# Layer 0 near path: the per-window edge counts move from VectorE to a ScalarE pass over the one-hot matrix

A Trainium2 kernel in raw Bass, reviewed for correctness before it was run.

## The reference

~~~python
import numpy as np
import jax
import jax.numpy as jnp
def _softmax(x, axis=-1):
    return jax.nn.softmax(x, axis=axis)
def _gelu(x):
    return jax.nn.gelu(x, approximate=True)
def _silu(x):
    return jax.nn.silu(x)
def _sigmoid(x):
    return jax.nn.sigmoid(x)
def _layernorm(x, axis=-1, eps=1e-05):
    m = jnp.mean(x, axis=axis, keepdims=True)
    v = jnp.var(x, axis=axis, keepdims=True)
    return (x - m) / jnp.sqrt(v + eps)
def _scatter_add(tgt, idx, src, axis=0):
    return tgt.at[idx].add(src)
def _segment_sum(src, seg, n):
    return jax.ops.segment_sum(src, seg, n)
kernel_name = 'mk_gnn_resnorm_d4_gnn_r8_fdc012'
def setup_inputs(seed: int=0):
    np.random.seed(seed)
    _w = jnp.asarray
    def _rec_inputs():
        import jax
        import jax.numpy as jnp
        _gk = jax.random.key(seed)
        x = -8.776e-05 + 1 * jax.random.normal(jax.random.fold_in(_gk, 1), (6250, 256), jnp.float32)
        _s = jax.random.randint(jax.random.fold_in(_gk, 2), (50000,), 0, 6250, jnp.int32)
        _d = jax.random.randint(jax.random.fold_in(_gk, 3), (50000,), 0, 6250, jnp.int32)
        _loop = jnp.arange(6250, dtype=jnp.int32)
        src = jnp.concatenate([_s, _d, _loop])
        dst = jnp.concatenate([_d, _s, _loop])
        _o = jnp.argsort(dst, stable=True)
        src = src[_o]
        dst = dst[_o]
        edge_attr_20 = jax.random.uniform(jax.random.fold_in(_gk, 11), (106250, 20), jnp.float32, 0.0, 1)
        edge_attr_64 = 0.000151818 + 1.00006 * jax.random.normal(jax.random.fold_in(_gk, 12), (106250, 64), jnp.float32)
        edge_weight = jax.random.uniform(jax.random.fold_in(_gk, 14), (106250,), jnp.float32, 0.0, 4.99999)
        return (x, src, dst, edge_attr_20, edge_attr_64, edge_weight)
    x, src, dst, edge_attr_20, edge_attr_64, edge_weight = _rec_inputs()
    def _L0_gnn_setup():
        import jax, jax.numpy as jnp
        import numpy as np
        H = 256
        R = 64
        N = 2500
        E = 40000
        CUTOFF_LO = 0.0
        CUTOFF_UP = 5.0
        LN_EPS = 1e-05
        def _layernorm(x, g, b):
            mu = jnp.mean(x, axis=-1, keepdims=True)
            var = jnp.var(x, axis=-1, keepdims=True)
            return (x - mu) * jax.lax.rsqrt(var + LN_EPS) * g + b
        def _cosine_cutoff(r):
            c = 0.5 * (jnp.cos(r * (jnp.pi / CUTOFF_UP)) + 1.0)
            return c * (r < CUTOFF_UP).astype(r.dtype)
        key = jax.random.key(seed)
        ks = jax.random.split(key, 16)
        def xavier(k, shape):
            fan_in, fan_out = (shape[1], shape[0])
            lim = np.sqrt(6.0 / (fan_in + fan_out))
            return jax.random.uniform(k, shape, jnp.float32, -lim, lim)
        x = jax.random.normal(ks[0], (N, H), jnp.float32)
        edge_index = jax.random.randint(ks[1], (2, E), 0, N, jnp.int64)
        edge_weight = jax.random.uniform(ks[2], (E,), jnp.float32, 0.0, CUTOFF_UP)
        edge_attr = jax.random.normal(ks[3], (E, R), jnp.float32)
        return {'x': x, 'edge_index': edge_index, 'edge_weight': edge_weight, 'edge_attr': edge_attr, 'ln_g': jnp.ones((H,), jnp.float32), 'ln_b': jnp.zeros((H,), jnp.float32), 'Wq': xavier(ks[4], (H, H)), 'bq': jnp.zeros((H,), jnp.float32), 'Wk': xavier(ks[5], (H, H)), 'bk': jnp.zeros((H,), jnp.float32), 'Wv': xavier(ks[6], (H, H)), 'bv': jnp.zeros((H,), jnp.float32), 'Wo': xavier(ks[7], (H, H)), 'bo': jnp.zeros((H,), jnp.float32), 'Wdk': xavier(ks[8], (H, R)), 'bdk': jnp.zeros((H,), jnp.float32), 'Wdv': xavier(ks[9], (H, R)), 'bdv': jnp.zeros((H,), jnp.float32)}
    _L0_gnn_all = _L0_gnn_setup()
    _L0_gnn_in = {k: v for k, v in _L0_gnn_all.items() if k in ('ln_g', 'ln_b', 'Wq', 'bq', 'Wk', 'bk', 'Wv', 'bv', 'Wo', 'bo', 'Wdk', 'bdk', 'Wdv', 'bdv')}
    del _L0_gnn_all
    def _L1_gnn_setup():
        import jax, jax.numpy as jnp
        import numpy as np
        N, E, HDIM, NG = (1250, 40000, 256, 20)
        BN_EPS = 1e-05
        key = jax.random.key(seed)
        ks = jax.random.split(key, 12)
        inp = {'x': jax.random.normal(ks[0], (N, HDIM), dtype=jnp.float32), 'rbf': jax.random.uniform(ks[1], (E, NG), dtype=jnp.float32), 'ei': jax.random.randint(ks[2], (2, E), 0, N, dtype=jnp.int64), 'Wf1': jax.random.normal(ks[3], (NG, HDIM), dtype=jnp.float32) / np.sqrt(NG), 'bf1': jnp.zeros((HDIM,), dtype=jnp.float32), 'Wf2': jax.random.normal(ks[4], (HDIM, HDIM), dtype=jnp.float32) / np.sqrt(HDIM), 'bf2': jnp.zeros((HDIM,), dtype=jnp.float32), 'Wu1': jax.random.normal(ks[5], (HDIM, HDIM), dtype=jnp.float32) / np.sqrt(HDIM), 'bu1': jnp.zeros((HDIM,), dtype=jnp.float32), 'Wu2': jax.random.normal(ks[6], (HDIM, HDIM), dtype=jnp.float32) / np.sqrt(HDIM), 'bu2': jnp.zeros((HDIM,), dtype=jnp.float32), 'gamma': jnp.ones((HDIM,), dtype=jnp.float32), 'beta': jnp.zeros((HDIM,), dtype=jnp.float32)}
        return inp
    _L1_gnn_all = _L1_gnn_setup()
    _L1_gnn_in = {k: v for k, v in _L1_gnn_all.items() if k in ('Wf1', 'bf1', 'Wf2', 'bf2', 'Wu1', 'bu1', 'Wu2', 'bu2', 'gamma', 'beta')}
    del _L1_gnn_all
    def _L2_gnn_setup():
        import jax, jax.numpy as jnp
        import numpy as np
        N_NODES = 12500
        N_EDGES = 400000
        D_IN = 256
        D_OUT = 256
        key = jax.random.key(seed)
        k1, k2, k3, k4 = jax.random.split(key, 4)
        x = jax.random.normal(k1, (N_NODES, D_IN), dtype=jnp.float32)
        edge_index = jax.random.randint(k2, (2, N_EDGES), 0, N_NODES, dtype=jnp.int64)
        limit = np.sqrt(6.0 / (D_IN + D_OUT)).astype(np.float32)
        W = jax.random.uniform(k3, (D_IN, D_OUT), dtype=jnp.float32, minval=-limit, maxval=limit)
        b = jnp.zeros((D_OUT,), dtype=jnp.float32)
        return {'x': x, 'edge_index': edge_index, 'W': W, 'b': b}
    _L2_gnn_all = _L2_gnn_setup()
    _L2_gnn_in = {k: v for k, v in _L2_gnn_all.items() if k in ('W', 'b')}
    del _L2_gnn_all
    def _L3_gnn_setup():
        import jax, jax.numpy as jnp
        import numpy as np
        N_NODES = 6250
        N_EDGES = 200000
        IN_DIM, OUT_DIM, N_HEADS = (256, 64, 4)
        EPS = 1e-12
        key = jax.random.key(seed)
        k1, k2, k3, k4, k5 = jax.random.split(key, 5)
        h = jax.random.normal(k1, (N_NODES, IN_DIM), dtype=jnp.float32)
        edge_index = jax.random.randint(k2, (2, N_EDGES), 0, N_NODES, dtype=jnp.int32)
        W = jax.random.normal(k3, (IN_DIM, OUT_DIM), dtype=jnp.float32) * 0.05
        Wl = jax.random.normal(k4, (N_HEADS, OUT_DIM), dtype=jnp.float32) * 0.05
        Wr = jax.random.normal(k5, (N_HEADS, OUT_DIM), dtype=jnp.float32) * 0.05
        b = jnp.zeros((OUT_DIM,), dtype=jnp.float32)
        return {'h': h, 'W': W, 'Wl': Wl, 'Wr': Wr, 'b': b, 'edge_index': edge_index}
    _L3_gnn_all = _L3_gnn_setup()
    _L3_gnn_in = {k: v for k, v in _L3_gnn_all.items() if k in ('W', 'Wl', 'Wr', 'b')}
    del _L3_gnn_all
    return {'x': x, 'src': src, 'dst': dst, 'edge_attr_20': edge_attr_20, 'edge_attr_64': edge_attr_64, 'edge_weight': edge_weight, 'L0_gnn_ln_g': _L0_gnn_in['ln_g'], 'L0_gnn_ln_b': _L0_gnn_in['ln_b'], 'L0_gnn_Wq': _L0_gnn_in['Wq'], 'L0_gnn_bq': _L0_gnn_in['bq'], 'L0_gnn_Wk': _L0_gnn_in['Wk'], 'L0_gnn_bk': _L0_gnn_in['bk'], 'L0_gnn_Wv': _L0_gnn_in['Wv'], 'L0_gnn_bv': _L0_gnn_in['bv'], 'L0_gnn_Wo': _L0_gnn_in['Wo'], 'L0_gnn_bo': _L0_gnn_in['bo'], 'L0_gnn_Wdk': _L0_gnn_in['Wdk'], 'L0_gnn_bdk': _L0_gnn_in['bdk'], 'L0_gnn_Wdv': _L0_gnn_in['Wdv'], 'L0_gnn_bdv': _L0_gnn_in['bdv'], 'L1_gnn_Wf1': _L1_gnn_in['Wf1'], 'L1_gnn_bf1': _L1_gnn_in['bf1'], 'L1_gnn_Wf2': _L1_gnn_in['Wf2'], 'L1_gnn_bf2': _L1_gnn_in['bf2'], 'L1_gnn_Wu1': _L1_gnn_in['Wu1'], 'L1_gnn_bu1': _L1_gnn_in['bu1'], 'L1_gnn_Wu2': _L1_gnn_in['Wu2'], 'L1_gnn_bu2': _L1_gnn_in['bu2'], 'L1_gnn_gamma': _L1_gnn_in['gamma'], 'L1_gnn_beta': _L1_gnn_in['beta'], 'L2_gnn_W': _L2_gnn_in['W'], 'L2_gnn_b': _L2_gnn_in['b'], 'L3_gnn_W': _L3_gnn_in['W'], 'L3_gnn_Wl': _L3_gnn_in['Wl'], 'L3_gnn_Wr': _L3_gnn_in['Wr'], 'L3_gnn_b': _L3_gnn_in['b']}
def reference(x, src, dst, edge_attr_20, edge_attr_64, edge_weight, L0_gnn_ln_g, L0_gnn_ln_b, L0_gnn_Wq, L0_gnn_bq, L0_gnn_Wk, L0_gnn_bk, L0_gnn_Wv, L0_gnn_bv, L0_gnn_Wo, L0_gnn_bo, L0_gnn_Wdk, L0_gnn_bdk, L0_gnn_Wdv, L0_gnn_bdv, L1_gnn_Wf1, L1_gnn_bf1, L1_gnn_Wf2, L1_gnn_bf2, L1_gnn_Wu1, L1_gnn_bu1, L1_gnn_Wu2, L1_gnn_bu2, L1_gnn_gamma, L1_gnn_beta, L2_gnn_W, L2_gnn_b, L3_gnn_W, L3_gnn_Wl, L3_gnn_Wr, L3_gnn_b):
    import jax
    import jax.numpy as jnp
    def _L0_gnn_ref(x, edge_index, edge_weight, edge_attr, ln_g, ln_b, Wq, bq, Wk, bk, Wv, bv, Wo, bo, Wdk, bdk, Wdv, bdv):
        import jax, jax.numpy as jnp
        import numpy as np
        H = 256
        R = 64
        N = 2500
        E = 40000
        CUTOFF_LO = 0.0
        CUTOFF_UP = 5.0
        LN_EPS = 1e-05
        def _layernorm(x, g, b):
            mu = jnp.mean(x, axis=-1, keepdims=True)
            var = jnp.var(x, axis=-1, keepdims=True)
            return (x - mu) * jax.lax.rsqrt(var + LN_EPS) * g + b
        def _cosine_cutoff(r):
            c = 0.5 * (jnp.cos(r * (jnp.pi / CUTOFF_UP)) + 1.0)
            return c * (r < CUTOFF_UP).astype(r.dtype)
        src = edge_index[0]
        dst = edge_index[1]
        x_norm = _layernorm(x, ln_g, ln_b)
        q = x_norm @ Wq.T + bq
        k = x_norm @ Wk.T + bk
        v = x_norm @ Wv.T + bv
        dk = jax.nn.silu(edge_attr @ Wdk.T + bdk)
        dv = jax.nn.silu(edge_attr @ Wdv.T + bdv)
        q_i = q[dst]
        k_j = k[src]
        v_j = v[src]
        attn = jnp.sum(q_i * k_j * dk, axis=1)
        attn = jax.nn.silu(attn) * _cosine_cutoff(edge_weight)
        msg = v_j * dv * attn[:, None]
        agg = jax.ops.segment_sum(msg, dst, num_segments=x.shape[0])
        out = agg @ Wo.T + bo
        return x + out
    def _L1_gnn_ref(x, rbf, Wf1, bf1, Wf2, bf2, Wu1, bu1, Wu2, bu2, gamma, beta, ei):
        import jax, jax.numpy as jnp
        import numpy as np
        N, E, HDIM, NG = (1250, 40000, 256, 20)
        BN_EPS = 1e-05
        row, col = (ei[0], ei[1])
        filt = jax.nn.silu(rbf @ Wf1 + bf1) @ Wf2 + bf2
        msg = x[col] * filt
        agg = jax.ops.segment_sum(msg, row, num_segments=x.shape[0])
        h = jax.nn.silu(agg @ Wu1 + bu1) @ Wu2 + bu2
        mean = jnp.mean(h, axis=0)
        var = jnp.mean(jnp.square(h - mean), axis=0)
        bn = gamma * (h - mean) * jax.lax.rsqrt(var + BN_EPS) + beta
        return x + bn
    def _L2_gnn_ref(x, edge_index, W, b):
        import jax, jax.numpy as jnp
        import numpy as np
        N_NODES = 12500
        N_EDGES = 400000
        D_IN = 256
        D_OUT = 256
        N = x.shape[0]
        h = x @ W
        loop = jnp.arange(N, dtype=edge_index.dtype)
        src = jnp.concatenate([edge_index[0], loop])
        dst = jnp.concatenate([edge_index[1], loop])
        deg = jax.ops.segment_sum(jnp.ones(dst.shape, dtype=h.dtype), dst, num_segments=N)
        dinv = jnp.where(deg > 0, jax.lax.rsqrt(deg), 0.0)
        norm = dinv[src] * dinv[dst]
        out = jax.ops.segment_sum(norm[:, None] * h[src], dst, num_segments=N) + b
        return jax.nn.leaky_relu(out, negative_slope=0.2)
    def _L3_gnn_ref(h, W, Wl, Wr, b, edge_index):
        import jax, jax.numpy as jnp
        import numpy as np
        N_NODES = 6250
        N_EDGES = 200000
        IN_DIM, OUT_DIM, N_HEADS = (256, 64, 4)
        EPS = 1e-12
        N = h.shape[0]
        H = Wl.shape[0]
        x = h @ W
        el = x @ Wl.T
        er = x @ Wr.T
        src, dst = (edge_index[0], edge_index[1])
        e = el[src] + er[dst]
        e = jnp.exp(jax.nn.leaky_relu(e, negative_slope=0.2))
        rowsum = jax.ops.segment_sum(e, src, num_segments=N)
        w = e / jnp.maximum(rowsum, EPS)[src]
        heads = [jax.ops.segment_sum(w[:, hd:hd + 1] * x[dst], src, num_segments=N) for hd in range(H)]
        out = jnp.stack(heads, axis=1)
        out = jax.nn.elu(out + b)
        return out.reshape(N, H * x.shape[1])
    edge_index = jnp.stack([src, dst])
    x = _layernorm(x + _L0_gnn_ref(x, edge_index, edge_weight, edge_attr_64, L0_gnn_ln_g, L0_gnn_ln_b, L0_gnn_Wq, L0_gnn_bq, L0_gnn_Wk, L0_gnn_bk, L0_gnn_Wv, L0_gnn_bv, L0_gnn_Wo, L0_gnn_bo, L0_gnn_Wdk, L0_gnn_bdk, L0_gnn_Wdv, L0_gnn_bdv), axis=-1)
    x = _layernorm(x + _L1_gnn_ref(x, edge_attr_20, L1_gnn_Wf1, L1_gnn_bf1, L1_gnn_Wf2, L1_gnn_bf2, L1_gnn_Wu1, L1_gnn_bu1, L1_gnn_Wu2, L1_gnn_bu2, L1_gnn_gamma, L1_gnn_beta, edge_index), axis=-1)
    x = _layernorm(x + _L2_gnn_ref(x, edge_index, L2_gnn_W, L2_gnn_b), axis=-1)
    x = _layernorm(x + _L3_gnn_ref(x, L3_gnn_W, L3_gnn_Wl, L3_gnn_Wr, L3_gnn_b, edge_index), axis=-1)
    return x
_drawn_inputs = setup_inputs
def setup_inputs(seed=0):
    import zlib
    import numpy as np
    out = dict(_drawn_inputs(seed))
    spreads = {'L0_gnn_ln_g': (1.0, 0.2),
     'L0_gnn_ln_b': (0.0, 0.1),
     'L0_gnn_bq': (0.0, 0.1),
     'L0_gnn_bk': (0.0, 0.1),
     'L0_gnn_bv': (0.0, 0.1),
     'L0_gnn_bo': (0.0, 0.1),
     'L0_gnn_bdk': (0.0, 0.1),
     'L0_gnn_bdv': (0.0, 0.1),
     'L1_gnn_bf1': (0.0, 0.1),
     'L1_gnn_bf2': (0.0, 0.1),
     'L1_gnn_bu1': (0.0, 0.379),
     'L1_gnn_bu2': (0.0, 0.8),
     'L1_gnn_gamma': (1.0, 0.2),
     'L1_gnn_beta': (0.0, 0.1),
     'L2_gnn_b': (0.0, 0.1),
     'L3_gnn_b': (0.0, 0.1)}
    factors = {'L3_gnn_Wl': 3.73}
    for name, (base, spread) in spreads.items():
        noise = np.random.default_rng([zlib.crc32(name.encode()), seed]).standard_normal(out[name].shape)
        drawn = base * np.exp(spread * noise) if base else spread * noise
        out[name] = jnp.asarray(drawn.astype(out[name].dtype))
    for name, factor in factors.items():
        out[name] = (out[name] * factor).astype(out[name].dtype)
    return out
~~~

## The kernel before

This version passed the check below.

Parts that the change does not touch are left out, as marked.

~~~python
import numpy as np
import concourse.bass as bass
from concourse import mybir
from contextlib import ExitStack
F32 = mybir.dt.float32
F32R = mybir.dt.float32r
I32 = mybir.dt.int32
BF16 = mybir.dt.bfloat16
ALU = mybir.AluOpType
ACT = mybir.ActivationFunctionType
AX = mybir.AxisListType
P = 128
N = 6250
E = 106250
H = 256
R64 = 64
R20 = 20
R20P = 32
B2R = 2 * R20P + 1
HEADS = 4
DOUT = 64
XR = DOUT + HEADS
PAY = HEADS * DOUT + HEADS
NT = -(-N // P) + 1
NP = NT * P
TRASH = NP - P
ET = 832
EP = ET * P
G = 8
NG = ET // G
NB = 5
KACC = 4
K3 = 8
ZROWS = -(-NP // (NG // 4))
ZROWS += -ZROWS % P
LN_EPS = 1e-5
TWO_PI = 2.0 * np.pi
ROUND = 12582912.0
# ... lines 39 to 41 left out
class Phase:
# ... lines 43 to 53 left out
    def sb(self, name, shape, dt=F32):
        return self.ctx.enter_context(self.nc.sbuf_tensor(f"{self.name}_{name}", shape, dt))
    def ps(self, name, shape, dt=F32):
        return self.ctx.enter_context(self.nc.psum_tensor(f"{self.name}_{name}", shape, dt))
    def sem(self, name):
        self.used.append(self.nc.alloc_semaphore(f"{self.name}_{name}"))
# ... lines 60 to 95 left out
def gnn_kernel(nc, A, out):
    ctx = ExitStack()
    with ctx, nc.allow_non_contiguous_dma(reason="small tables of weights and indices"):
        def dram(name, shape, dt=F32):
            return nc.dram_tensor(name, shape, dt, kind="Internal").ap()
        def keep(name, shape, dt=F32):
            return ctx.enter_context(nc.sbuf_tensor(name, shape, dt))
        T = Tables()
# ... lines 104 to 166 left out
def edge_indices(nc, A, T):
    with Phase(nc, "ix") as ph:
# ... lines 169 to 225 left out
        def _(pe):
# ... lines 227 to 230 left out
            pe.wait_ge(s_far, 2)
            nc.tensor.matmul(ps_far[:], ones[:], count[:], start=True, stop=True).then_inc(s_flag, 1)
        @block.vector
        def _(dve):
# ... lines 235 to 257 left out
            dve.wait_ge(s_const, 11)
            nc.vector.tensor_scalar(T.window[:], ps_base[:], T.iota_col[:], None, ALU.add).then_inc(s_win, 1)
            nc.vector.tensor_copy(T.base[:], ps_base[0:1, :]).then_inc(s_win, 1)
            dst_g = T.dst_f[:].rearrange("p (g u) -> p g u", u=G)
# ... lines 262 to 267 left out
            for k in range(2):
                nc.vector.reduce_sum(count[:, k:k + 1], beyond[:, k, :], axis=AX.X).then_inc(s_far, 1)
            dve.wait_ge(s_sin, 1)
            dve.wait_ge(s_turn, 5)
            nc.vector.scalar_tensor_tensor(T.cut[:], T.cut[:], 1.0, inside[:], ALU.add, ALU.mult).then_inc(s_turn, 1)
            dve.wait_ge(s_flag, 1)
            nc.vector.reduce_sum(count[0:1, 0:1], ps_far[0:1, :], axis=AX.X).then_inc(s_flag, 1)
            dve.wait_ge(s_flag, 2)
            nc.vector.tensor_copy(T.far[:], count[0:1, 0:1])
def edge_indices_far(nc, A, T):
    with Phase(nc, "fx") as ph:
# ... lines 279 to 325 left out
        def _(dve):
            def far():
# ... lines 328 to 336 left out
                with dve.Fori(0, NG) as g:
# ... lines 338 to 341 left out
                    for k in range(2):
                        for u in range(G):
                            nc.vector.scalar_tensor_tensor(same[:, k, u, :], rows[k][:, u, :], cols[:, k, u:u + 1],
                                                           T.earlier[:], ALU.is_equal, ALU.mult,
                                                           accum_out=count[:, k, u:u + 1]).then_inc(s_same, 1)
                    dve.wait_ge(s_same, (g + 1) * 2 * G)
                    for k in range(2):
# ... lines 349 to 352 left out
                    for u in range(G):
                        nc.vector.tensor_scalar(hot_lo[:, u, :], T.iota_row[:], cols[:, 2, u:u + 1], None,
                                                ALU.is_equal)
                        nc.vector.tensor_scalar(hot_hi[:, u, :], T.iota_row[:, 0:NT], cols[:, 3, u:u + 1], None,
                                                ALU.is_equal).then_inc(s_hot, 1)
                    dve.wait_ge(s_hot, (g + 1) * G)
                    dve.wait_ge(s_count, (g + 1) * 2)
# ... lines 360 to 372 left out
def node_qkv(nc, A, ident, tiles, q_tab, qs_tab, kv_tab, zeros, accs):
    IT = NT // NB
    with Phase(nc, "qkv") as ph:
# ... lines 376 to 389 left out
        (s_w, s_xfree, s_stats, s_var, s_sqrt, s_rinv, s_norm, s_t, s_xT, s_m, s_y, s_hi, s_lo, s_st, s_yfree, s_go,
         s_zero) = (ph.sem(n) for n in ("w", "xfree", "stats", "var", "sqrt", "rinv", "norm", "t", "xT", "m", "y",
                                        "hi", "lo", "st", "yfree", "go", "zero"))
        block = ph.block()
# ... lines 394 to 470 left out
        def _(act):
            act.sem_inc(s_xT, 2)
            act.wait_ge(s_w, 16 * 8)
            def high(it, h, u):
                act.wait_ge(s_y, it * NB + u + 3)
                nc.scalar.activation(ys[:, h, u, 0, :], y[:, h, u, 0:H], ACT.Copy).then_inc(s_hi, 1)
            def step(it, b, h, last):
                if not last:
# ... lines 479 to 512 left out
def edge_layer0(nc, A, T):
    with Phase(nc, "e0") as ph:
# ... lines 515 to 531 left out
        ps_m = ph.ps("ps_m", [P, 2, 512])
        s_w, s_one = ph.sem("w"), ph.sem("one")
        s_ld = ph.sems("ld", 2)
        s_ldfree = ph.sem("ldfree")
        s_ge = ph.sems("ge", G)
        s_gfree = ph.sem("gfree")
        s_go = ph.sem("go")
        s_dl, s_si, s_cols, s_qk, s_raw, s_vd = (ph.sem(n) for n in ("dl", "si", "cols", "qk", "raw", "vd"))
        s_rs, s_att, s_same, s_sum, s_msg = (ph.sem(n) for n in ("rs", "att", "same", "sum", "msg"))
        s_add = ph.sem("add")
        def far_sp(sp):
            with sp.Fori(0, NG // 2) as b:
# ... lines 544 to 588 left out
        def far_act(act):
            nc.scalar.activation(msg[:, :, H:H + 1], T.zeros[:, None, 0:1].to_broadcast([P, 2, 1]), ACT.Copy)
            act.sem_inc(s_msg, 2)
            with act.Fori(0, NG) as g:
                for u in range(G):
                    act.wait_ge(s_dl, g * G + u + 1)
                    nc.scalar.activation(ps_d[:, u % 2, :], ps_d[:, u % 2, :], ACT.Silu).then_inc(s_si, 1)
                act.wait_ge(s_raw, (g + 1) * G)
                nc.scalar.activation(att[:, 0, :], raw[:], ACT.Silu).then_inc(s_rs, 1)
                for u in range(G):
                    act.wait_ge(s_sum, g * G + u + 1)
                    act.wait_ge(s_add, g * G * 16 + max(u, 1) * 16)
                    nc.scalar.activation(msg[:, u % 2, 0:H], ps_m[:, u % 2, 0:H], ACT.Copy).then_inc(s_msg, 1)
        def far_dve(dve):
            dve.sem_inc(s_gfree, G)
            dve.sem_inc(s_vd, 2)
            with dve.Fori(0, NG // 2) as b:
                for h in range(2):
                    g = b * 2 + h
                    nc.vector.tensor_copy(cols[:, 0, :], T.dst_f[:, ds(g * G, G)]).then_inc(s_cols, 1)
                    nc.vector.tensor_copy(cols[:, 1, :], T.cut[:, ds(g * G, G)]).then_inc(s_cols, 1)
                    for u in range(G):
                        n = g * G + u
                        dve.wait_ge(s_ge[u], (g + 1) * 32)
                        nc.vector.tensor_tensor(qk[:, u % 2, :], q[:, u, :], kv[:, u, 0:H], ALU.mult).then_inc(s_qk, 1)
                        dve.wait_ge(s_si, n + 1)
                        nc.vector.tensor_tensor(vd[:, u, :], kv[:, u, H:2 * H], ps_d[:, u % 2, H:2 * H],
                                                ALU.mult).then_inc(s_gfree, 1)
                        dve.wait_ge(s_qk, n + 1)
                        nc.vector.tensor_tensor_reduce(out=junk[:, u, :], in0=qk[:, u % 2, :], in1=ps_d[:, u % 2, 0:H],
                                                       scale=1.0, scalar=0.0, op0=ALU.mult, op1=ALU.add,
                                                       accum_out=raw[:, u:u + 1]).then_inc(s_raw, 1)
                        dve.wait_ge(s_raw, n + 1)
                        dve.sem_inc(s_vd, 1)
                    dve.wait_ge(s_rs, g + 1)
                    dve.wait_ge(s_cols, (g + 1) * 2)
                    nc.vector.tensor_tensor(att[:, 1, :], att[:, 0, :], cols[:, 1, :], ALU.mult).then_inc(s_att, 1)
                    dve.wait_ge(s_att, g + 1)
                    for u in range(G):
                        nc.vector.tensor_scalar(same[:, u, :], rows[:, h, u, :], cols[:, 0, u:u + 1],
                                                att[:, 1, u:u + 1], ALU.is_equal, ALU.mult).then_inc(s_same, 1)
                    dve.wait_ge(s_sum, (g + 1) * G)
        s_tile = [ph.sems(f"tile{h}_", G) for h in range(2)]
        hotT = ph.sb("hotT", [P, 2, G * P], F32R)
        win = ph.sb("win", [P, 2, 2 * H], F32R)
        kv2 = ph.sb("kv2", [P, 2, G, 2 * H])
        qk2 = ph.sb("qk2", [P, 2, 2, H])
        vd2 = ph.sb("vd2", [P, 2, G, H])
        att2 = ph.sb("att2", [P, 2, 3, G])
        hot = ph.sb("hot", [P, 2, G, P])
        count = ph.sb("count", [P, 2])
        cut2 = ph.sb("cut2", [P, 2, G])
        off2 = ph.sb("off2", [P, 2, G])
        agg = ph.sb("agg", [P, 2, H + 1])
        ps_q = ph.ps("ps_q", [P, 2, 2, H])
        ps_k = ph.ps("ps_k", [P, 2, 2, H])
        ps_a = ps_m
        banks = [ps_d[:, 0, :], ps_d[:, 1, :], ps_k[:, 0].rearrange("p a d -> p (a d)"),
                 ps_k[:, 1].rearrange("p a d -> p (a d)")]
        dkv = [ps_d[:].rearrange("p t (a d) -> p t a d", a=2), ps_k[:]]
        s_hotT, s_q, s_pair, s_hotA, s_red, s_agg, s_vp = (
            ph.sem(n) for n in ("hotT", "q", "pair", "hotA", "red", "agg", "vp"))
        LAST = NG // 2 - 1
        def near_sp(sp):
            with sp.Fori(0, NG // 2) as b:
                for h in range(2):
                    g = b * 2 + h
                    first = sp.value_load(T.base[0:1, ds(g, 1)], min_val=0, max_val=NP - P)
                    sp.wait_ge(s_gfree, g + 1)
                    sp.dma_start(ea[0:R64, h, :], A["ea64T"][:, ds(g * G * P, G * P)]).then_inc(s_ld[h], 16)
                    sp.dma_start(rows[:, h].rearrange("p u f -> p (u f)"),
                                 bcast_rows(T.dst_rows[ds(g * G * P, G * P)], P)).then_inc(s_ld[h], 16)
                    sp.dma_start(isrc[:, h, :], A["src_cols"][:, ds(g * G, G)]).then_inc(s_ld[h], 16)
                    sp.dma_start(win[:, h, :].bitcast(F32), T.qs_tab[ds(first, P), :]).then_inc(s_ld[h], 16)
        def near_pool(pool):
            start_additions(pool, [T.acc0], T.zeros, [s_add])
            def gathers(g, b, h):
                pool.wait_ge(s_ld[h], (b + 1) * 64)
                pool.wait_ge(s_gfree, g + 1)
                pool.sem_inc(s_go, 1)
                for u in range(G):
                    pool.indirect_dma_start(kv2[:, h, u, :], None, T.kv_tab,
                                            bass.IndirectOffsetOnAxis(isrc[:, h, u:u + 1], 0)).then_inc(s_tile[h][u], 16)
            def add(g, h):
                first = pool.value_load(T.base[0:1, ds(g, 1)], min_val=0, max_val=NP - P)
                pool.wait_ge(s_agg, g + 3)
                pool.wait_ge(s_add, (g + 1) * 16)
                pool.sem_inc(s_go, 1)
                pool.dma_start(T.acc0[ds(first, P), :], agg[:, h, :], accum_op=ALU.add).then_inc(s_add, 16)
            gathers(0, 0, 0)
            gathers(1, 0, 1)
            with pool.Fori(0, LAST) as b:
                gathers(b * 2 + 2, b + 1, 0)
                add(b * 2, 0)
                gathers(b * 2 + 3, b + 1, 1)
                add(b * 2 + 1, 1)
            add(NG - 2, 0)
            add(NG - 1, 1)
            pool.wait_ge(s_add, (NG + 1) * 16)
        def near_pe(pe):
            def pair(g, b, h, i):
                if i == 0:
                    pe.wait_ge(s_ld[h], (b + 1) * 64)
                n = g * 4 + i
                pe.wait_ge(s_vp, n + 1)
                for v in range(2):
                    u = 2 * i + v
                    nc.tensor.matmul(banks[u % 4], ea[:, h, u * P:(u + 1) * P], w[:], start=True,
                                     stop=True).then_inc(s_dl, 1)
                pe.wait_ge(s_pair, n + 1)
                if i == 0:
                    pe.wait_ge(s_hotT, g + 1)
                for v in range(2):
                    e = hotT[:, h, (2 * i + v) * P:(2 * i + v + 1) * P]
                    nc.tensor.matmul(ps_q[:, i % 2, v, :], e, win[:, h, 0:H], start=True, stop=False)
                    nc.tensor.matmul(ps_q[:, i % 2, v, :], e, win[:, h, H:2 * H], start=False,
                                     stop=True).then_inc(s_q, 1)
            def reduce(g, h, us):
                for u in us:
                    pe.wait_ge(s_hotA, g * G + u + 1)
                    nc.tensor.matmul(ps_a[:, h, 0:H], hot[:, h, u, :], vd2[:, h, u, :], start=(u == 0),
                                     stop=(u == G - 1)).then_inc(s_red, 1)
            def group(g, b, h, start=False):
                pair(g, b, h, 0)
                pair(g, b, h, 1)
                if not start:
                    reduce(g - 1, 1 - h, range(0, G // 2))
                pair(g, b, h, 2)
                if not start:
                    reduce(g - 1, 1 - h, range(G // 2, G))
                pair(g, b, h, 3)
            group(0, 0, 0, start=True)
            group(1, 0, 1)
            with pe.Fori(1, NG // 2) as b:
                group(b * 2, b, 0)
                group(b * 2 + 1, b, 1)
            reduce(NG - 1, 1, range(G))
        def near_act(act):
            act.sem_inc(s_agg, 2)
            def filt(g, i):
                act.wait_ge(s_dl, g * G + 2 * i + 2)
                o = dkv[i % 2].rearrange("p t a d -> p (t a d)")
                nc.scalar.activation(o, o, ACT.Silu).then_inc(s_si, 1)
            def sums(g, h):
                act.wait_ge(s_red, (g + 1) * G)
                act.wait_ge(s_add, (g + 1) * 16)
                act.sem_inc(s_go, 1)
                nc.scalar.activation(agg[:, h, H:H + 1], count[:, h:h + 1], ACT.Copy)
                nc.scalar.activation(agg[:, h, 0:H], ps_a[:, h, 0:H], ACT.Copy).then_inc(s_agg, 1)
            def group(g, h, start=False):
                filt(g, 0)
                filt(g, 1)
                filt(g, 2)
                if not start:
                    sums(g - 1, 1 - h)
                filt(g, 3)
                act.wait_ge(s_raw, (g + 1) * G)
                nc.scalar.activation(att2[:, h, 1, :], att2[:, h, 0, :], ACT.Silu).then_inc(s_rs, 1)
            group(0, 0, start=True)
            group(1, 1)
            with act.Fori(1, NG // 2) as b:
                group(b * 2, 0)
                group(b * 2 + 1, 1)
            sums(NG - 1, 1)
        def near_dve(dve):
            dve.sem_inc(s_gfree, 2)
            dve.sem_inc(s_pair, 2)
            dve.sem_inc(s_vp, 2)
            def onehots(g, b, h):
                dve.wait_ge(s_ld[h], (b + 1) * 64)
                dve.wait_ge(s_agg, g + 1)
                dve.sem_inc(s_go, 1)
                nc.vector.tensor_copy(cut2[:, h, :], T.cut[:, ds(g * G, G)]).then_inc(s_cols, 1)
                nc.vector.tensor_copy(off2[:, h, :], T.off_f[:, ds(g * G, G)]).then_inc(s_cols, 1)
                nc.vector.tensor_scalar(hotT[:, h, :], rows[:, h].rearrange("p u f -> p (u f)"),
                                        T.window[:, ds(g, 1)], None, ALU.is_equal, ALU.add,
                                        accum_out=count[:, h:h + 1]).then_inc(s_hotT, 1)
            def attention(g, b, h, pairs):
                for i in pairs:
                    n = g * 4 + i
                    u = 2 * i
                    for v in range(2):
                        dve.wait_ge(s_tile[h][u + v], (b + 1) * 16)
                    dve.wait_ge(s_q, g * G + u + 2)
                    nc.vector.tensor_tensor(qk2[:, i % 2], ps_q[:, i % 2], kv2[:, h, u:u + 2, 0:H],
                                            ALU.mult).then_inc(s_pair, 1)
                    dve.wait_ge(s_si, n + 1)
                    nc.vector.tensor_tensor(vd2[:, h, u:u + 2, :], dkv[i % 2][:, :, 1, :], kv2[:, h, u:u + 2, H:2 * H],
                                            ALU.mult).then_inc(s_vd, 1)
                    dve.wait_ge(s_pair, n + 3)
                    for v in range(2):
                        nc.vector.tensor_tensor_reduce(out=junk[:, u + v, :], in0=qk2[:, i % 2, v, :],
                                                       in1=dkv[i % 2][:, v, 0, :], scale=1.0, scalar=0.0,
                                                       op0=ALU.mult, op1=ALU.add,
                                                       accum_out=att2[:, h, 0, u + v:u + v + 1]).then_inc(s_raw, 1)
                    dve.wait_ge(s_raw, g * G + u + 2)
                    dve.sem_inc(s_vp, 1)
                if i == 3:
                    dve.wait_ge(s_vd, g * 4 + 4)
                    dve.sem_inc(s_gfree, 1)
            def weigh(g, h):
                dve.wait_ge(s_rs, g + 1)
                dve.wait_ge(s_cols, (g + 1) * 2)
                nc.vector.tensor_tensor(att2[:, h, 2, :], att2[:, h, 1, :], cut2[:, h, :], ALU.mult).then_inc(s_att, 1)
                dve.wait_ge(s_att, g + 1)
                for u in range(G):
                    nc.vector.tensor_scalar(hot[:, h, u, :], T.iota_row[:], off2[:, h, u:u + 1],
                                            att2[:, h, 2, u:u + 1], ALU.is_equal, ALU.mult).then_inc(s_hotA, 1)
            def group(g, b, h, last=False):
                attention(g, b, h, range(3))
                if not last:
                    onehots(g + 1, b + h, 1 - h)
                attention(g, b, h, (3,))
                weigh(g, h)
            onehots(0, 0, 0)
            with dve.Fori(0, LAST) as b:
                group(b * 2, b, 0)
                group(b * 2 + 1, b, 1)
            group(NG - 2, LAST, 0)
            group(NG - 1, LAST, 1, last=True)
        block = ph.block()
        @block.sync
# ... lines 811 to 831 left out
def edge_layer1(nc, A, T):
    with Phase(nc, "e1") as ph:
# ... lines 834 to 849 left out
        ps_m = ph.ps("ps_m", [P, 2, 512])
        s_w = ph.sem("w")
        s_ld = ph.sems("ld", 2)
        s_rowfree, s_dyn = ph.sem("rowfree"), ph.sem("dyn")
        s_ge = [ph.sems(f"ge{h}_", G) for h in range(2)]
        s_win = ph.sems("win", 2)
        s_gfree, s_go, s_cols, s_h, s_hid, s_f, s_prod, s_same, s_sum, s_msg = (
            ph.sem(n) for n in ("gfree", "go", "cols", "h", "hid", "f", "prod", "same", "sum", "msg"))
        s_add = ph.sems("add", KACC)
        def far_sp(sp):
# ... lines 860 to 917 left out
        def far_act(act):
# ... lines 919 to 922 left out
            with act.Fori(0, NG) as g:
                for q in range(2):
# ... lines 925 to 928 left out
                    for v in range(4):
# ... lines 930 to 932 left out
                        act.wait_ge(s_add[k], (g * (G // KACC) + u // KACC + 1) * 16)
                        nc.scalar.activation(msg[:, k, :], ps_m[:, u % 2, 0:H], ACT.Copy).then_inc(s_msg, 1)
        def far_dve(dve):
            dve.sem_inc(s_gfree, 2)
            dve.sem_inc(s_prod, 2)
            with dve.Fori(0, NG // 2) as b:
                for h in range(2):
# ... lines 940 to 943 left out
                    for u in range(G):
# ... lines 945 to 947 left out
                        nc.vector.tensor_scalar(same[:, u % 4, :], rows[:, h, u, :], cols[:, u:u + 1], None,
                                                ALU.is_equal).then_inc(s_same, 1)
                        dve.wait_ge(s_ge[h][u], (b + 1) * 16)
                        dve.wait_ge(s_f, n + 1)
# ... lines 952 to 955 left out
        rowd = ph.sb("rowd", [P, 2, G * P])
        hotT = ph.sb("hotT", [P, 2, G * P], F32R)
        win = ph.sb("win", [P, 2, 2 * H], F32R)
        first_of = ph.sb("first_of", [P, 2, G, P], F32R)
        count = ph.sb("count", [P, 2, G])
        place = ph.sb("place", [P, 2, 3, G])
        uniq = ph.sb("uniq", [P, 2, G], I32)
# ... lines 963 to 974 left out
        ps_x = ph.ps("ps_x", [P, 2, 2, H])
        s_hotT, s_x, s_xs, s_fo, s_pl, s_id, s_b2, s_out, s_eah, s_eas, s_hi, s_lo = (
            ph.sem(n) for n in ("hotT", "x", "xs", "fo", "pl", "id", "b2", "out", "eah", "eas", "hi", "lo"))
        ps_f2 = ps_f[:].rearrange("p t (a d) -> p t a d", a=2)
        ps_m2 = ps_m[:].rearrange("p t (a d) -> p t a d", a=2)
        LAST = NG // 2 - 1
# ... lines 981 to 1014 left out
        def near_pe(pe):
# ... lines 1016 to 1027 left out
            def filters(g, b, h, i):
                n = g * 4 + i
                q = i // 2
                if i == 0:
                    pe.wait_ge(s_win[h], (b + 1) * 16)
                pe.wait_ge(s_hotT, g + 1)
                pe.wait_ge(s_xs, n + 1)
                for v in range(2):
                    e = hotT[:, h, (2 * i + v) * P:(2 * i + v + 1) * P]
                    nc.tensor.matmul(ps_x[:, i % 2, v, :], e, win[:, h, 0:H], start=True, stop=False)
                    nc.tensor.matmul(ps_x[:, i % 2, v, :], e, win[:, h, H:2 * H], start=False,
# ... lines 1039 to 1078 left out
        def near_act(act):
# ... lines 1080 to 1089 left out
            def features(g, i):
                act.wait_ge(s_x, g * G + 2 * i + 2)
                act.wait_ge(s_prod, g * 4 + i + 1)
                nc.scalar.activation(xs[:, i % 2], ps_x[:, i % 2], ACT.Copy).then_inc(s_xs, 1)
            def messages(g, i):
                n = g * 4 + i
                act.wait_ge(s_sum, n + 9)
                for v in range(2):
                    u = 2 * i + v
                    if not isinstance(g, int) or 2 * g + u // KACC:
                        act.wait_ge(s_add[u % KACC], (g * (G // KACC) + u // KACC) * 16)
                nc.scalar.activation(msg2[:, i], ps_m2[:, i % 2], ACT.Copy).then_inc(s_msg, 1)
            def rounded(m, b, h, q):
                if q == 0:
                    act.wait_ge(s_ld[h], (b + 1) * 96)
                half = slice(q * 512, (q + 1) * 512)
                nc.scalar.activation(eas[:, h, half], ea[:, h, half], ACT.Copy).then_inc(s_eah, 1)
            def high(g, i):
                n = g * 4 + i
                act.wait_ge(s_prod, n + 3)
                act.wait_ge(s_sum, n + 5)
                nc.scalar.activation(prod_s[:, i, :, 0, :], prod2[:, i], ACT.Copy).then_inc(s_hi, 1)
            def group(g, b, h, start=False, last=False):
                hidden(g * 2 + 1, 1)
# ... lines 1114 to 1141 left out
        def near_dve(dve):
# ... lines 1143 to 1173 left out
            def onehots(g, b, h):
                dve.wait_ge(s_ld[h], (b + 1) * 96)
                dve.wait_ge(s_f, g * 4 + 4)
                nc.vector.tensor_scalar(hotT[:, h, :], rowd[:, h, :], T.window[:, ds(g, 1)], None,
                                        ALU.is_equal).then_inc(s_hotT, 1)
                dve.wait_ge(s_id, g + 1)
                dve.sem_inc(s_dyn, 1)
# ... lines 1181 to 1184 left out
            def firsts(g, h, us):
                for u in us:
                    nc.vector.scalar_tensor_tensor(first_of[:, h, u, :], rows[:, h, u, :], src2[:, h, u:u + 1],
                                                   T.earlier[:], ALU.is_equal, ALU.mult,
                                                   accum_out=count[:, h, u:u + 1]).then_inc(s_fo, 1)
            def places(g, h):
                dve.wait_ge(s_fo, (g + 1) * G)
# ... lines 1192 to 1264 left out
def edge_layer2(nc, A, T):
    with Phase(nc, "e2") as ph:
# ... lines 1267 to 1322 left out
        def far_act(act):
            act.sem_inc(s_msg, 2)
            with act.Fori(0, NG) as g:
                for u in range(G):
                    act.wait_ge(s_sum, g * G + u + 1)
                    act.wait_ge(s_add, g * G * 16 + max(u, 1) * 16)
                    nc.scalar.activation(msg[:, u % 2, :], ps_m[:, u % 2, 0:H], ACT.Copy).then_inc(s_msg, 1)
        def far_dve(dve):
            dve.sem_inc(s_gfree, 2)
            with dve.Fori(0, NG // 2) as b:
                for h in range(2):
# ... lines 1334 to 1337 left out
                    for u in range(G):
                        nc.vector.tensor_scalar(same[:, u, :], rows[:, h, u, :], cols[:, u:u + 1], None,
                                                ALU.is_equal).then_inc(s_same, 1)
                    dve.wait_ge(s_sum, (g + 1) * G)
                    dve.sem_inc(s_gfree, 1)
# ... lines 1343 to 1351 left out
        Q = NG // 4
        def near_sp(sp):
            with sp.Fori(0, Q) as b:
# ... lines 1355 to 1357 left out
                for h in range(4):
                    sp.wait_ge(s_agg, b * 4 + h + 1)
                    sp.dma_start(isrc4[:, h, :], A["src_cols"][:, ds((b * 4 + h) * G, G)]).then_inc(s_ix[h], 16)
            sp.wait_ge(s_zero, Q * K3 * 16)
        def near_pool(pool):
# ... lines 1363 to 1369 left out
            def add(g, h):
                first = pool.value_load(T.base[0:1, ds(g, 1)], min_val=0, max_val=NP - P)
                pool.wait_ge(s_agg, g + 5)
                pool.wait_ge(s_add, (g + 1) * 16)
                pool.sem_inc(s_go, 1)
# ... lines 1375 to 1394 left out
        def near_act(act):
            act.sem_inc(s_agg, 4)
            with act.Fori(0, Q) as b:
                for h in range(4):
                    g = b * 4 + h
                    act.wait_ge(s_red, (g + 1) * G)
                    act.wait_ge(s_add, (g + 1) * 16)
                    nc.scalar.activation(agg[:, h % 2, :], ps_a[:, h % 2, 0:H], ACT.Copy).then_inc(s_agg, 1)
        def near_dve(dve):
            with dve.Fori(0, NG // 2) as b:
                for h in range(2):
                    g = b * 2 + h
                    dve.wait_ge(s_agg, g + 3)
                    dve.sem_inc(s_ldfree, 1)
                    nc.vector.tensor_copy(off2[:, h, :], T.off_f[:, ds(g * G, G)]).then_inc(s_cols, 1)
                    dve.wait_ge(s_cols, g + 1)
                    for u in range(G):
                        nc.vector.tensor_scalar(hot[:, h, u, :], T.iota_row[:], off2[:, h, u:u + 1], None,
                                                ALU.is_equal).then_inc(s_hot, 1)
        block = ph.block()
        @block.sync
# ... lines 1416 to 1429 left out
def edge_layer3(nc, A, T):
    with Phase(nc, "e3") as ph:
# ... lines 1432 to 1491 left out
        def far_act(act):
            act.sem_inc(s_msg, 2)
            with act.Fori(0, NG) as g:
                act.wait_ge(s_z, (g + 1) * 2)
                nc.scalar.activation(pay[:, :, HEADS * DOUT:PAY], z[:, 1, :, :], ACT.Exp).then_inc(s_exp, 1)
                for u in range(G):
                    act.wait_ge(s_sum, g * G + u + 1)
                    act.wait_ge(s_add[u % K3], (g * (G // K3) + u // K3 + 1) * 16)
                    nc.scalar.activation(msg[:, u % K3, :], ps_m[:, u % 2, 0:PAY], ACT.Copy).then_inc(s_msg, 1)
        def far_dve(dve):
            dve.sem_inc(s_gfree, 2)
            with dve.Fori(0, NG // 2) as b:
                for h in range(2):
# ... lines 1505 to 1514 left out
                    for u in range(G):
                        nc.vector.tensor_scalar(same[:, u, :], rows[:, h, u, :], cols[:, u:u + 1], None,
                                                ALU.is_equal).then_inc(s_same, 1)
                    dve.wait_ge(s_exp, g + 1)
                    for u in range(G):
# ... lines 1520 to 1550 left out
        LAST = NG // 2 - 1
        WE = NT * HEADS
# ... lines 1553 to 1586 left out
        def near_pe(pe):
# ... lines 1588 to 1600 left out
            def features(g, h, i):
                pe.wait_ge(s_pay, g * 4 + i + 1)
                pe.wait_ge(s_payb, g * 4 + i + 1)
                for v in range(2):
                    e = slice((2 * i + v) * P, (2 * i + v + 1) * P)
                    o = ps_x[:, i % 2 * 2 + v, 0:XR]
                    nc.tensor.matmul(o, hotT[:, h, e], win_s[:, h, 0, :], start=True, stop=False)
                    nc.tensor.matmul(o, hotT[:, h, e], win_s[:, h, 1, :], start=False, stop=True).then_inc(s_x, 1)
            def sums(g, h, i):
                n = g * 4 + i
# ... lines 1611 to 1639 left out
        def near_act(act):
# ... lines 1641 to 1654 left out
            def messages(g, i):
                n = g * 4 + i
                act.wait_ge(s_sum, n + 9)
                for v in range(2):
                    u = 2 * i + v
                    act.wait_ge(s_add[u], (g + 1) * 16)
                nc.scalar.activation(msg2[:, i], ps_m[:, :, 0:PAY], ACT.Copy).then_inc(s_msg, 1)
            def group(g, start=False):
                for i in range(4):
# ... lines 1664 to 1676 left out
        def near_dve(dve):
# ... lines 1678 to 1685 left out
            def hots(g, b, h):
# ... lines 1687 to 1692 left out
                nc.vector.tensor_scalar(hotL[:, h, :], rowl[:, h, :], T.iota_col[:], None,
                                        ALU.is_equal).then_inc(s_hot, 1)
                dve.wait_ge(s_sm, g * G + G)
                dve.sem_inc(s_go, 1)
                nc.vector.tensor_copy(src2[:, h, :], T.src_f[:, ds(g * G, G)])
                nc.vector.tensor_copy(hi2[:, h, :], T.hi_f[:, ds(g * G, G)]).then_inc(s_cols, 1)
            def same_source(g, b, h, u):
# ... lines 1700 to 1702 left out
                nc.vector.tensor_scalar(same2[:, h, u, :], rows[:, h, u, :], src2[:, h, u:u + 1], None,
                                        ALU.is_equal).then_inc(s_sm, 1)
            def payload(g, i):
                n = g * 4 + i
# ... lines 1707 to 1763 left out
def node_after0(nc, A, ident, ones_row, tiles, acc0, x1_tab, x1s_tab, deg):
    with Phase(nc, "n0") as ph:
# ... lines 1766 to 1823 left out
        def _(act):
            act.sem_inc(s_xT, 2)
            def copies(it, h):
                for u in range(NB):
# ... lines 1828 to 1830 left out
                    act.wait_ge(s_m, n + 1)
                    nc.scalar.activation(xT[:, v, :, :], ps_t[:, v, 0:2, :], ACT.Copy).then_inc(s_xT, 1)
            def step(it, b, h, last):
                layernorm_root(nc, act, rstd, s_var, s_sqrt, it)
# ... lines 1835 to 1837 left out
                act.wait_ge(s_yfree, it + 1)
                nc.scalar.activation(parts[:, h, :, 0, :], yhat[:, h], ACT.Copy).then_inc(s_hi, 1)
            copies(0, 0)
            both_slots(act, step)
# ... lines 1842 to 1884 left out
def node_after1(nc, A, ident, tiles, acc1, x1_tab, x2_tab, hs_tab, deg, dinv):
    with Phase(nc, "n1") as outer:
        hT = outer.sb("hT", [P, 2, NP])
        with Phase(nc, "n1a") as ph:
# ... lines 1889 to 1916 left out
            def _(pe):
# ... lines 1918 to 1921 left out
                def turn(it, h, u):
# ... lines 1923 to 1929 left out
                    done.then_inc(s_t, 1)
                def layer(o, w, x, sem):
                    for c in range(2):
                        for k in range(2):
                            done = nc.tensor.matmul(o[:, c * P:(c + 1) * P], w[:, k, c * P:(c + 1) * P], x[:, k, :],
                                                    start=(k == 0), stop=(k == 1))
                    done.then_inc(sem, 1)
                def second(it, h, u):
                    n = it * NB + u
# ... lines 1939 to 1957 left out
            def _(act):
# ... lines 1959 to 1961 left out
                def copy(it, h, u):
# ... lines 1963 to 1966 left out
                    nc.scalar.activation(aT[:, v].rearrange("p a b -> p (a b)"), ps_t[:, v, 0:2 * P],
                                         ACT.Copy).then_inc(s_aT, 1)
                def step(it, b, h, last):
                    for u in range(NB):
# ... lines 1971 to 2009 left out
        with Phase(nc, "n1b") as ph:
# ... lines 2011 to 2087 left out
            def _(act):
# ... lines 2089 to 2104 left out
                def step(it, b, h, last):
# ... lines 2106 to 2110 left out
                    for u in range(NB):
# ... lines 2112 to 2115 left out
                        nc.scalar.activation(xT[:, v].rearrange("p a b -> p (a b)"), ps_t[:, v, 0:2 * P],
                                             ACT.Copy).then_inc(s_xT, 1)
                        if u > 0:
                            scaled(it, h, u - 1)
# ... lines 2120 to 2184 left out
def node_after2(nc, A, ident, tiles, acc2, hs_tab, x2_tab, x3_tab, xr_tab, el_tab, el_res, dinv):
    IT = NT // NB
    WC = DOUT + 2 * HEADS
    with Phase(nc, "n2") as ph:
# ... lines 2189 to 2254 left out
        def _(act):
            act.wait_ge(s_wp, 2)
            nc.scalar.activation(w[:, :, DOUT:WC], ps_w[:, 0:16].rearrange("p (c n) -> p c n", c=2),
                                 ACT.Copy).then_inc(s_wc, 1)
            act.sem_inc(s_xr, 2)
            act.sem_inc(s_xT, 2)
            def kept(it, h, u):
# ... lines 2262 to 2265 left out
                nc.scalar.activation(el_res[:, ds(n, 1), :], ps_y[:, v, None, XR:WC], ACT.Copy)
                nc.scalar.activation(xr[:, h, u, :], ps_y[:, v, 0:WC], ACT.Copy).then_inc(s_xr, 1)
            def step(it, b, h, last):
                if not last:
                    layernorm_root(nc, act, rstd, s_var, s_sqrt, it + 1)
                act.wait_ge(s_yfree, it + 1)
                for u in range(NB):
# ... lines 2273 to 2276 left out
                    nc.scalar.activation(xT[:, v].rearrange("p a b -> p (a b)"), ps_t[:, v, 0:2 * P],
                                         ACT.Copy).then_inc(s_xT, 1)
                    if u > 0:
                        kept(it, h, u - 1)
# ... lines 2281 to 2284 left out
        def _(dve):
            dve.sem_inc(s_free, 2)
            dve.wait_ge(s_w, 80)
            S = 3 + NB
# ... lines 2289 to 2334 left out
def node_after3(nc, T, tiles, b3, out):
    IT = NT // NB
    HD = HEADS * DOUT
    with Phase(nc, "n3") as ph:
# ... lines 2339 to 2388 left out
        def _(dve):
# ... lines 2390 to 2392 left out
            S = NB + 3
# ... lines 2394 to 2423 left out
_INS = ["x", "src_cols", "src_rows", "dst_cols", "dst_rows", "ew_cols", "ea20T", "ea64T", "ln_g", "ln_b",
# ... lines 2425 to 2453 left out
def kernel(**inputs):
# ... lines 2455 to 2458 left out
    for name, a in lay_out(inputs).items():
        arrays[f"in_{name}_dram"] = a
        A[name] = nc.dram_tensor(f"in_{name}_dram", a.shape, mybir.dt.from_np(a.dtype), kind="ExternalInput").ap()
    out = nc.dram_tensor("out_0_dram", (NP, H), F32, kind="ExternalOutput").ap()
# ... lines 2463 to 2466 left out
~~~

## The change

The near path of `edge_layer0` needs, for each node of a group's window, the number of edges that end there. VectorE used to make that count as an accumulator output while it built `hotT`. The change leaves VectorE a plain `is_equal` and has ScalarE copy `hotT` into a throwaway bf16 tile `ones_out`, with `accum_out` giving the row sums in `count`. A new semaphore `s_cnt` tells `sums` when the count is ready, so the busy vector queue gets a lighter instruction.

~~~diff
--- before.py
+++ after.py
@@ -636,8 +636,10 @@
         vd2 = ph.sb("vd2", [P, 2, G, H])
         att2 = ph.sb("att2", [P, 2, 3, G])
         hot = ph.sb("hot", [P, 2, G, P])
         count = ph.sb("count", [P, 2])
+        ones_out = ph.sb("ones_out", [P, G * P], BF16)
+        s_cnt = ph.sem("cnt")
         cut2 = ph.sb("cut2", [P, 2, G])
         off2 = ph.sb("off2", [P, 2, G])
         agg = ph.sb("agg", [P, 2, H + 1])
         ps_q = ph.ps("ps_q", [P, 2, 2, H])
@@ -728,9 +730,15 @@
             def filt(g, i):
                 act.wait_ge(s_dl, g * G + 2 * i + 2)
                 o = dkv[i % 2].rearrange("p t a d -> p (t a d)")
                 nc.scalar.activation(o, o, ACT.Silu).then_inc(s_si, 1)
+            def counts(g, h):
+                act.wait_ge(s_hotT, g + 1)
+                act.wait_ge(s_agg, g + 1)
+                nc.scalar.activation(ones_out[:], hotT[:, h, :].bitcast(F32), ACT.Copy,
+                                     accum_out=count[:, h:h + 1]).then_inc(s_cnt, 1)
             def sums(g, h):
+                act.wait_ge(s_cnt, g + 1)
                 act.wait_ge(s_red, (g + 1) * G)
                 act.wait_ge(s_add, (g + 1) * 16)
                 act.sem_inc(s_go, 1)
                 nc.scalar.activation(agg[:, h, H:H + 1], count[:, h:h + 1], ACT.Copy)
@@ -741,8 +749,9 @@
                 filt(g, 2)
                 if not start:
                     sums(g - 1, 1 - h)
                 filt(g, 3)
+                counts(g, h)
                 act.wait_ge(s_raw, (g + 1) * G)
                 nc.scalar.activation(att2[:, h, 1, :], att2[:, h, 0, :], ACT.Silu).then_inc(s_rs, 1)
             group(0, 0, start=True)
             group(1, 1)
@@ -760,10 +769,9 @@
                 dve.sem_inc(s_go, 1)
                 nc.vector.tensor_copy(cut2[:, h, :], T.cut[:, ds(g * G, G)]).then_inc(s_cols, 1)
                 nc.vector.tensor_copy(off2[:, h, :], T.off_f[:, ds(g * G, G)]).then_inc(s_cols, 1)
                 nc.vector.tensor_scalar(hotT[:, h, :], rows[:, h].rearrange("p u f -> p (u f)"),
-                                        T.window[:, ds(g, 1)], None, ALU.is_equal, ALU.add,
-                                        accum_out=count[:, h:h + 1]).then_inc(s_hotT, 1)
+                                        T.window[:, ds(g, 1)], None, ALU.is_equal).then_inc(s_hotT, 1)
             def attention(g, b, h, pairs):
                 for i in pairs:
                     n = g * 4 + i
                     u = 2 * i
~~~

## The check

The check is the build for the chip, then a run in the instruction-level simulator with its race detector on. The run must end, and the outputs must be finite and agree with the reference within bounds. The ways it can end:

A. it passes
B. a data race: two accesses to the same memory (SBUF, PSUM or DRAM) that nothing orders, a PSUM bank conflict among them
C. a semaphore race: a wait that different increments can meet, or an increment or clear that is not ordered with a wait and can change what the wait sees
D. deadlock or hang: instructions wait on each other for ever, whether the build finds the cycle, the simulator stops, or the run times out
E. NaN or inf turns up in an output or on the way
F. wrong values: finite, but they differ from the reference by more than the check allows
G. a read of memory that was never written or still holds another tile's data, or an access out of bounds
H. the build refuses the kernel: no space, an operand or instruction that the hardware rules do not allow, or a check of the builder such as low-precision accumulation
I. the chip stops the program with an error

## The review, before the run

NG is 104, slots are h = g % 2, and `s_agg` starts at 2 from `act.sem_inc(s_agg, 2)`. After `sums(k)` it stands at k + 3.

**`hotT`, the riskiest buffer.** It has a new reader, ScalarE in `counts(g, h)`. The read follows the write through `act.wait_ge(s_hotT, g + 1)`. The next write to the slot is `onehots(g + 2)`, which waits for `s_agg` at g + 3, and only `sums(g)` brings it there. `sums(g)` now begins with `act.wait_ge(s_cnt, g + 1)`, so `counts(g)` has completed before the slot is overwritten. The ordering of PE reads against this write is unchanged. PE and ScalarE both only read.

**`count`.** ScalarE is now both writer and reader. Write to read is ordered by `s_cnt`, which the accumulating activation increments and `sums` waits for. Read to next write: `counts(g + 2)` waits for `s_agg` at g + 3, the increment of `sums(g)`. That increment is on the second activation, one after the read of `count`. The earlier version relied on the same in-order completion when VectorE waited on `s_agg`, and it passed. VectorE no longer touches the tile.

**`ones_out`.** There is one slot, written on every trip and never read. Between `counts(g)` and `counts(g + 1)` ScalarE runs `sums(g)`, which waits for `s_cnt` at g + 1. The two writes are therefore ordered, including the peeled groups 0 and 1.

**Counts of increments.** `s_cnt` gains one per group: two peeled and 102 in `Fori(1, NG // 2)`, 104 in all. `sums` waits for 1 to 104, the last in `sums(NG - 1, 1)`. Each group's `counts` comes before its `sums`, so no wait exceeds what can arrive. All increments come from one engine in order. At `counts(g)`, `s_agg` is already g + 2 against a wait of g + 1; for g = 0 it is 2 against 1.

**Deadlock.** `counts(g)` waits for `onehots(g)`, which VectorE runs in group g - 1 (or before the loop). That needs `s_agg` at g + 1, from `sums(g - 2)`, already issued in ScalarE group g - 1. Also, `filt(g, 3)` just before needs PE's last pair of group g, and PE has by then passed its own `s_hotT` wait. The new wait adds no cycle. The silu that raises `s_rs` is only delayed.

**Values.** The VectorE call keeps `is_equal` and drops the reduction; `edge_layer1` uses the same plain form for its `hotT`. The entries are 0 or 1 and a row has 1024 of them, so the fp32 sum is exact, and bf16 also holds 0 and 1 exactly. The Trainium skill page "ScalarE activation tables: per-element evaluation and per-set limits" says that the accumulator output sums the fp32 results along the free dimension. Copy applies no bias, so the count is the old one.

**Shapes and dtypes.** `hotT[:, h, :].bitcast(F32)` is [128, 1024], equal to `ones_out`; the same kind of bitcast is used on `win`. `accum_out` is a [128, 1] fp32 column, so the accumulation itself is not low precision.

**Space.** `ones_out` costs 2 KiB per partition. The visible e0 tiles and plausible sizes for the hidden ones come to about 140 KiB, with perhaps 30 to 40 KiB of kept tables. The skill page "SBUF — State Buffer" leaves about 208 KiB usable. One more semaphore among roughly fifty in the phase is no strain.

**Least trust.** The activation with `accum_out` deserves it: the visible code has no other ScalarE accumulation. The builder could object to the bf16 discard output, or the accumulator could carry over from an earlier instruction. Nothing in the visible code suggests either. The hidden allocations are the second doubt.

Chances: A 86, B 4, C 1, D 1, E 1, F 2, G 1, H 4, I 0.

Forecast: A

## The result

The version passed the check.

## Which parts matter

Each of these was run through the same check:

- the change without its part at lines 764 to 765 (from `T.window[:, ds(g, 1)], None, ALU.is_equal, ALU.add,`) of the kernel before: passed the check

## Why

The change moves one write, the row count of `hotT`, from VectorE to ScalarE. In doing so it adds a reader of `hotT` and a scratch tile `ones_out`. Each hazard that creates is closed by a line. `NG` is 104 and `h` is the parity of `g`.

**The new read of `hotT`.** `counts(g, h)` begins with `act.wait_ge(s_hotT, g + 1)`, and VectorE raises `s_hotT` once per group on the instruction that writes `hotT`. The slot is next written by `onehots(g + 2, ...)`, which waits for `s_agg` at g + 3. `s_agg` starts at 2 and each `sums` adds 1, so g + 3 arrives only with `sums(g, h)`. That function now opens with `act.wait_ge(s_cnt, g + 1)`, and `s_cnt` is raised by the pass that read `hotT`. The read is therefore finished before the overwrite.

**The `count` column.** The accumulating activation increments `s_cnt`, and `sums` waits for it before it copies `count[:, h:h + 1]` into `agg`. Two groups later the slot is written again, after `act.wait_ge(s_agg, g + 1)`. That value means `sums(g - 2)` has finished, and it was the slot's last reader.

**`ones_out`.** It has one slot and two consecutive writers, `counts(g)` and `counts(g + 1)`. In code order `sums(g, h)`, with its `s_cnt` wait, stands between them in ScalarE's group g + 1. This holds for the peeled groups 0 and 1 too.

**Progress.** In ScalarE's order within group g stand `sums(g - 1)`, `filt(g, 3)`, `counts(g)`, then the silu that raises `s_rs`. On VectorE, `onehots(g)` stands in group g - 1, ahead of all of `attention(g)` and `weigh(g)`. `counts(g)` thus waits for something VectorE issues before anything that needs ScalarE's group g. `s_cnt` collects 2 + 51 × 2 = 104 increments, and the waits run from 1 to 104.

**Values.** Each row holds 1024 zeros and ones, so an fp32 sum is exact, and the bf16 copy is never read. The passing version has no other writer of `count` in the near path, so a sum added to the tile's old bytes would have met bytes never written to `count` at group 0.

**The run with a part left out.** With the VectorE lines as before, both engines write `count`. The VectorE write carries the `s_hotT` increment that `counts` waits for, so ScalarE writes second. VectorE's next write to the slot waits for `s_agg` at g + 3, after `sums(g)`. That run passed, so the double write is ordered, and ScalarE's sum replaces VectorE's rather than adding to it, provided the check notices a doubled count.

**Other edits (not run).** Raising the `s_agg` wait in `counts(g)` to g + 3 would hang ScalarE, because `sums(g)` stands later in the same queue. In group 0, dropping the wait on `s_hotT` would leave the read of `hotT` ordered only through PE: `filt(g, 3)`, just before `counts(g)`, waits for `s_dl` increments that PE issues after its own `s_hotT` wait, so a `counts(0)` moved ahead of `filt(0, 1)` would lose that cover. Dropping the `s_cnt` wait would still leave `count` ordered by the chain through `s_rs`, `s_hotA` and `s_red`, and `hotT` by the `s_rs` wait in `weigh(g)`.

**Not settled.** No run shows whether the `s_agg` wait in `counts` is needed, whether the change is faster, or how far `count` could be off before the check noticed. That the check's inputs take the near path is inferred from about 17 edges per node, hence about 60 nodes per 1024-edge group in a 128-row window.

## On a chip

The page "VectorE: DVE Perf Modes" reports that on trn2 a ScalarE accumulator output used as the next instruction's `scale` operand without a semaphore is read stale; here the `s_cnt` wait stands between the accumulation and the copy of `count`, so that case does not arise. The read of `count` in `sums` still carries no increment of its own; the one on the activation after it stands for it, which rests on ScalarE completing in order, and nothing shown runs this kernel on a chip.

## The review in hindsight

The forecast of A was right. The deciding step was the chain for `hotT`: "`sums(g)` now begins with `act.wait_ge(s_cnt, g + 1)`, so `counts(g)` has completed before the slot is overwritten". It tied the new reader to a release that VectorE already waited for, and the same wait covered `ones_out` and `count`.

The place given least trust, the activation with `accum_out` and a bf16 discard output, proved harmless: the build accepted it and the values agreed. The space figure of "about 140 KiB" rested partly on guesses for hidden tiles, so it supported the forecast less firmly than the semaphore counts did. The review also took for granted that the near path is the one exercised, which the edges-per-window arithmetic would have supported.

## What to carry to other kernels

When a reduction moves to another engine, list the new reader of the source buffer and check that the signal which frees that buffer now waits for this reader as well. Check the scratch output of the new instruction too: with one slot, something must order each write after the one before. Then place each new wait in its engine's code order and confirm that what it waits for does not stand later in the same queue, or depend on something that does.
